# A change to a kernel

A Trainium2 kernel in raw Bass for eight cores. Each change is traced through the code before it is run; then its result is given, and at the end why.

## The inputs

From the reference program:

~~~python
kernel_name = 'mk_macaron_d1_jaxref_r4_af1aa5'
~~~

The reference program's inputs, by name, type and shape, before any split over the cores:

~~~text
L0_attn_x: float32 [16, 1024, 256]
L0_attn_norm_w: float32 [256]
L0_attn_w_in: float32 [256, 1024]
L0_attn_conv_w: float32 [512, 1, 4]
L0_attn_conv_b: float32 [512]
L0_attn_w_x: float32 [512, 48]
L0_attn_w_dt: float32 [16, 512]
L0_attn_b_dt: float32 [512]
L0_attn_A_log: float32 [512, 16]
L0_attn_D: float32 [512]
L0_attn_w_out: float32 [512, 256]
L0_ffn_w_gate: float32 [704, 256]
L0_ffn_w_up: float32 [704, 256]
L0_ffn_w_down: float32 [256, 704]
~~~

## The kernel

This version passes the check below. Parts that the changes do not touch are left out, as marked.

~~~python
import numpy as np
import concourse.bass as bass
from concourse import mybir
from contextlib import ExitStack
F32 = mybir.dt.float32
ALU = mybir.AluOpType
ACT = mybir.ActivationFunctionType
AX = mybir.AxisListType
P = 128
CORES = 8
SEQS, L, D = 2, 1024, 256
UT = 512
NU = SEQS * L // UT
PER_SEQ = L // UT
UK = UT // P
DI, NS, TAPS = 512, 16, 4
RANK = 16
FF = 704
BLK = 16
KD = D // P
ND = DI // P
FK = -(-FF // P)
BANK = 512
LN_EPS = 1e-5
RMS_EPS = 2.0 ** -23
KEPT = (0, 2)
POOL_BANKS, KEPT_BANKS, DECAY_BANKS, NKEPT = (0, 1, 2, 3), (4, 5), (6, 7), 2
BANKS_FOR = {'turn_h': (2, 3), 'gate': (0, 1), 'up': (0, 1), 'x_turn': (0, 1, 3), 'h_turn': (0, 1, 3), 'h_turn_rest': (0, 1, 3), 'down': (0, 1, 3), 'turn_in': (3,), 'project_in': (3,), 'project_x': (3,), 'turn_c': (3,), 'project_dt': (3,), 'skip': (3,), 'project_z': (3,), 'turn_y': (3,), 'project_out': (3,)}
NDEC, NST, NB = len(DECAY_BANKS), 3, 3
TO_STEP = float(2 ** 22)
LEAST = 1.25 * TO_STEP
# ... lines 32 to 39 left out
ENGINES = ("SP", "POOL", "ACT", "PE", "DVE")
# ... lines 41 to 55 left out
HOP_NS = {("ACT", "ACT"): 50, ("ACT", "DVE"): 142, ("ACT", "PE"): 270, ("ACT", "POOL"): 218, ("ACT", "SP"): 145,
          ("DVE", "ACT"): 128, ("DVE", "DVE"): 127, ("DVE", "PE"): 200, ("DVE", "POOL"): 155, ("DVE", "SP"): 120,
          ("PE", "ACT"): 197, ("PE", "DVE"): 197, ("PE", "PE"): 0, ("PE", "POOL"): 272, ("PE", "SP"): 200,
          ("POOL", "ACT"): 100, ("POOL", "DVE"): 167, ("POOL", "PE"): 200, ("POOL", "POOL"): 102, ("POOL", "SP"): 67,
          ("SP", "ACT"): 100, ("SP", "DVE"): 100, ("SP", "PE"): 100, ("SP", "POOL"): 100, ("SP", "SP"): 50}
CARRY_GROUPS = [range(0, NS // 2), range(NS // 2, NS)]
GROUPS = {(which, u): [range(UK)] for which in (FFN1, MIX, FFN2) for u in range(NU)}
GROUPS[MIX, 0] = [range(k, k + 1) for k in range(UK)]
GROUPS[FFN2, NU - 1] = [range(0, UK // 2), range(UK // 2, UK)]
BY_SCALAR = [(which, u) for which, u in GROUPS if u > 0 and which != FFN2 or u + 1 < NU and which == FFN2]
BY_VECTOR = [k for k in range(UK) if k not in KEPT]
CHUNK = FF // 2
# ... lines 68 to 81 left out
PORT_PARTS = {"scale", "divide", "add", "subtract"}
def schedule():
    steps, last_of, on_port, takes, leaves, spare = {}, {}, set(), {}, {}, set()
    def step(engine, ns, name, *args, after=(), follows=(), kind=None, lag=0, take=None, leave=None):
        key = (engine, name, *args)
        if engine == "POOL" and name != "load" or engine == "DVE" and (name in PORT_STEPS or PORT_PARTS.intersection(args)):
            on_port.add(key)
        kind = (engine, name, kind)
        before = {k: HOP_NS[k[0], engine] for k in after if not any(isinstance(n, int) and n < 0 for n in k)}
        if kind in last_of:
            before.setdefault(last_of[kind], 0)
        for k in follows:
            before.setdefault(k, 0)
        assert all(k in steps or k[1] in LATER for k in before), (key, before)
        last_of[kind] = key
        steps[key] = (ns, lag, before)
        if take:
            takes[key] = take
        if leave:
            leaves[key] = leave
    LATER = {"ffn_out", "h_turn", "x_turn", "h_step", "x_step", "project_out", "accumulate", "softplus", "keep_resid",
             "keep_out", "turn_y", "feed", "gate_up", "skip", "delta_u", "h_turn_rest", "down", "scan", "project_x"}
# ... lines 104 to 107 left out
    step("POOL", 1500, "load")
    for n, (w, tiles) in enumerate(WEIGHTS.items()):
        last_of_before = [("DVE", "weight", v, len(WEIGHTS[v]) - 1, "subtract") for v in list(WEIGHTS)[:n][-1:]]
        share = lambda ns, p: 70 + ns * (tiles[p][1] - tiles[p][0]) * (FF if w == "down" else D) // (FK * D)
        before = {p: [("SP", "load", w, p)] for p in range(len(tiles))}
# ... lines 113 to 119 left out
        for part in ("add", "subtract"):
# ... lines 121 to 123 left out
        for p in range(len(tiles)):
            step("POOL", share(2600, p), "weight", w, p, "rescale", after=[("DVE", "weight", w, p, "subtract")])
            step("PE", share(2300, p), "weight", w, p, "turn", after=[("POOL", "weight", w, p, "rescale"), ("POOL", "load")] +
                 [("ACT", "weight", "up", 1, "place")] * (w == "down"), kind="turn")
            step("ACT", share(1320, p), "weight", w, p, "place", after=[("PE", "weight", w, p, "turn")], kind="place")
    step("ACT", 200, "constants", after=[("SP", "load", "small")])
    step("DVE", 2580, "constants", after=[("ACT", "constants"), ("POOL", "load")])
    def statistics(which, u, g, after):
# ... lines 132 to 139 left out
        step("POOL", 1250 if (which, u) in BY_SCALAR else 1480, "stats", which, u, g, kind=kind, after=after)
    for i, (which, u, k) in enumerate(TILES):
# ... lines 142 to 150 left out
        x_step("ACT", 520, "norm", ("POOL", "stats", which, u, group_no), ("PE", "x_turn", i - 2))
        x_step("DVE", 340, "largest", ("ACT", "x_step", i, "norm"), x("scale", i - 1))
        x_step("DVE", 80, "scale", x("largest"), ("POOL", "x_step", i - 2, "rescale"))
# ... lines 154 to 156 left out
        x_step("DVE", 340, "add", ("ACT", "x_step", i, "size"))
        x_step("DVE", 340, "subtract", x("add"))
        x_step("POOL", 621, "rescale", x("subtract"))
        step("PE", 221, "x_turn", i, after=[("POOL", "x_step", i, "rescale"), ("PE", "gate_up", i - 1, GU_END)] +
             [("ACT", "weight", "gate", 1, "place")] * (i == 0), take=("x_turn", i))
        step("ACT", 312, "x_turn", i, after=[("PE", "x_turn", i)], leave=("x_turn", i))
        def h_step(engine, ns, part, *after, chunk=None, leave=None):
            step(engine, ns, "h_step", i, part, *(() if chunk is None else (chunk,)), kind=part, after=after, leave=leave)
        for piece, (c, up) in enumerate(GU_PIECES):
            step("PE", 1185, "gate_up", i, piece, take=("up" if up else "gate", i, c),
                 follows=[("PE", "h_turn_rest", i - 4)] * (i >= 4), after=[("ACT", "x_turn", i)] +
                 [("ACT", "weight", "up", 1, "place")] * (i == 0))
            if up:
                step("ACT", 393, "tanh_g", i, c, after=[("PE", "gate_up", i, piece - 1), h("subtract", i - 2)])
                h_step("DVE", 435, "silu", ("ACT", "tanh_g", i, c), chunk=c, leave=("gate", i, c))
                h_step("DVE", 435, "up", ("DVE", "h_step", i, "silu", c), ("PE", "gate_up", i, piece), chunk=c, leave=("up", i, c))
        h_step("DVE", 800, "largest", ("DVE", "h_step", i, "up", CHUNKS - 1), h("divide", i - 1))
        h_step("DVE", 100, "scale", h("largest"), ("POOL", "h_step", i - 2, "rescale"))
        h_step("DVE", 350, "inverse", h("scale"))
        h_step("DVE", 800, "divide", h("inverse"), ("PE", "h_turn_rest", i - 2))
        h_step("ACT", 718, "size", h("divide"))
        h_step("DVE", 800, "add", ("ACT", "h_step", i, "size"))
        h_step("DVE", 800, "subtract", h("add"))
        h_step("POOL", 1386, "rescale", h("subtract"))
        step("PE", 434, "h_turn", i, after=[("POOL", "h_step", i, "rescale"), ("PE", "down", i - 1, len(DOWN_PIECES) - 1)] +
# ... lines 182 to 188 stand in the diff
        if (which, u) == (FFN2, NU - 1):
            spare.update((name, i, *c) for name in ("x_turn", "gate", "up", "h_turn", "h_turn_rest", "down")
                         for c in ([(n,) for n in range(CHUNKS)] if name in ("gate", "up") else [()]))
        if which == FFN2:
            step("SP", 100, "ffn_out", i, after=[("DVE", "ffn_out", i)])
    uses, last_use, reads = {}, {}, {"ACT": 0, "DVE": 0}
    def use(name, *args, parts, readers, all_banks=False):
        key, reader = (name, *args), readers[-1][0]
        reads[reader] += 1
        uses[key] = (len(uses) + 1, reader, reads[reader])
        if all_banks:
            spare.add(key)
        for p, (ns, after) in enumerate(parts):
            step("PE", ns, name, *args, p, after=after, follows=[last_use["PE"]] if "PE" in last_use else [("ACT", "weight", "down", 0, "place")],
                 take=None if p else key)
            last_use["PE"] = before = ("PE", name, *args, p)
        for n, (engine, ns) in enumerate(readers):
            step(engine, ns, name, *args, after=[before], follows=[last_use[engine]] if engine in last_use else (),
                 leave=key if n == len(readers) - 1 else None)
            last_use[engine] = before = (engine, name, *args)
    def mixer_start(u):
        m = NS * u
        for g, group in enumerate(GROUPS[MIX, u]):
            statistics(MIX, u, g, [("DVE", "ffn_out", TILES.index((FFN1, u, group[-1])))] + [("DVE", "constants")] * (u == 0))
            for k in group:
                step("ACT", 493, "layer_norm", u, k, after=[("POOL", "stats", MIX, u, g), ("POOL", "keep_resid", u - 1),
# ... lines 215 to 217 left out
            step("POOL", 930, "rms_norm", u, g, after=[("ACT", "square", u, k)])
            step("ACT", 400 * len(group), "rms_norm", u, g, after=[("POOL", "rms_norm", u, g)])
        step("POOL", 2300, "keep_resid", u, after=[("ACT", "layer_norm", u, UK - 1)])
# ... lines 221 to 223 left out
        for d in range(ND):
            use("project_in", u, d, parts=[(1712, [sp(u - 1, 1), ("ACT", "turn_in", u, KD - 1)])], readers=[("ACT", 1200)],
# ... lines 226 to 229 left out
            step("DVE", 600, "act_u", u, d, after=[("ACT", "tanh_u", u, d), product(u - 1), ("ACT", "skip", u - 1, ND - 1)])
# ... lines 231 to 240 left out
        if u == 0:
            step("ACT", 1850, "log", u, "exp", after=[("ACT", "project_dt", u, ND - 1)])
            step("DVE", 1150, "softplus", u, "kept", after=[("ACT", "log", u, "exp"), ("POOL", "keep_resid", u)])
            step("DVE", 2200, "softplus", u, "lost", after=[("DVE", "softplus", u, "kept")])
            step("DVE", 2200, "softplus", u, "rest", after=[("DVE", "softplus", u, "lost")])
            for half in range(2):
                step("ACT", 2200 if half == 0 else 920, "log", u, half, after=[("ACT", "log", u, "exp")])
                step("DVE", 1140, "softplus", u, half, after=[("ACT", "log", u, half), ("DVE", "softplus", u, "rest")])
                step("DVE", 1140, "delta_u", u, half, after=[sp(u, half), ("DVE", "act_u", u, ND - 1)])
            step("DVE", 150, "clear_first", after=[("ACT", "project_dt", u, ND - 1)])
        else:
# ... lines 252 to 254 left out
            step("POOL", 9000, "softplus", u, 1, after=[("DVE", "softplus", u, 0)])
            step("POOL", 4500, "delta_u", u, after=[sp(u, 1), ("DVE", "act_u", u, ND - 1)])
        if u % PER_SEQ:
            step("DVE", 380, "first_decay", u, after=[sp(u, 1)])
            step("ACT", 250, "first_decay", u, after=[("DVE", "first_decay", u)])
            for g, group in enumerate(CARRY_GROUPS):
                step("POOL", 250, "first_state", u, g, after=[("ACT", "first_decay", u), ("ACT", "carry", m - NS + group[-1])])
        for d in range(ND):
            use("skip", u, d, parts=[(940, [])], readers=[("ACT", 480)])
    sp = lambda u, k: ("DVE" if u == 0 or k == 0 else "POOL", "softplus", u, k)
    product = lambda u, half=1: ("DVE", "delta_u", u, half) if u == 0 else ("POOL", "delta_u", u)
    def mixer_end(u):
        def gate(d):
            use("project_z", u, d, parts=[(1712, [sp(u, 1)] * (u + 1 == NU))], readers=[("ACT", 500), ("DVE", 600)], all_banks=u + 1 == NU)
        def gated(d):
            use("turn_y", u, d, parts=[(450, [("DVE", "accumulate", NS * (u + 1) - 1, UK - 1), ("DVE", "keep_out", u, KEPT[-1]),
                                              ("POOL", "keep_resid", min(u + 1, NU - 1))])],
                readers=[("DVE", 600)], all_banks=u + 1 == NU)
        if u + 1 < NU:
# ... lines 274 to 281 left out
        for k2 in range(UK // 2):
            use("project_out", u, k2, parts=[(1700, [("DVE", "turn_y", u, ND - 1)])] * 2, readers=[("DVE", 600)],
                all_banks=u + 1 == NU)
    def fetch(m):
        step("SP", 100, "b_fetch", m, after=[("POOL", "feed", m - NB, 1)] + [("SP", "b_out", m // NS)], lag=2300)
    def mixer_scan(u):
        for m in range(NS * u, NS * (u + 1)):
            n = m % NS
            if n >= NB:
                fetch(m)
            for half in range(2):
                step("POOL", 2350, "feed", m, half, after=[("SP", "b_fetch", m), product(u, half), ("PE", "turn_h", m - NST, UK - 1)] +
                     [("ACT", "carry", m - NST)] * ((m - NST) // NS % PER_SEQ + 1 < PER_SEQ))
                if u % PER_SEQ:
                    step("POOL", 200, "carry_in", m, half, after=[("POOL", "feed", m, half),
                                                                 ("POOL", "first_state", u, [n in g for g in CARRY_GROUPS].index(True))])
            for half in range(2):
# ... lines 299 to 310 stand in the diff
                    step("PE", 896, "keep", m, k, after=[("ACT", "accumulate", m, k)] + [("DVE", "keep_out", u - 1, k)] * (n == 0))
        for k in KEPT:
            step("DVE", 660, "keep_out", u, k, after=[("PE", "keep", NS * (u + 1) - 1, k)])
    reader = lambda k: "ACT" if k in KEPT else "DVE"
    mixer_start(0)
    for u in range(NU):
        mixer_scan(u)
        if u + 1 < NU:
            mixer_start(u + 1)
        mixer_end(u)
    nexts, needs = {k: [] for k in steps}, {k: [] for k in steps}
    for key, (_, _, before) in steps.items():
        for k, hop in before.items():
            delay = hop and hop + steps[k][1]
# ... lines 325 to 331 stand in the diff
        at, free = dict.fromkeys(steps, 0), dict.fromkeys(ENGINES, 0)
        waiting, starts, order = {e: [] for e in ENGINES}, {}, {e: [] for e in ENGINES}
        port_free, took = 0, {}
        for k in steps:
            if not missing[k]:
                waiting[k[0]].append((0, -rank[k], k))
        free_at, last_in, held = dict.fromkeys(range(8), 0), {}, {}
        free_at.update(dict.fromkeys(KEPT_BANKS + DECAY_BANKS, 0))
        def may_take(use):
            return range(8) if use in spare else BANKS_FOR.get(use[0], POOL_BANKS)
        def ready(c):
            if banks is not None and c[2] in takes:
                return max(c[0], min(free_at[b] for b in may_take(takes[c[2]])))
            return max(c[0], port_free) if c[2] in on_port else c[0]
        while len(starts) < len(steps):
# ... lines 347 to 353 left out
            took[key] = (clock.run(starts[key], ns) - starts[key] if clock else ns * pace) if e == "PE" else ns
# ... lines 355 to 357 left out
            if banks is not None:
# ... lines 359 to 364 left out
                if left:
                    for b in (held.pop(left),) if left in held else RELEASED[key]:
                        free_at[b], last_in[b] = free[e] + HOP_NS[e, "PE"], key
                if key[1] == "clear_first":
                    free_at.update(dict.fromkeys(KEPT_BANKS + DECAY_BANKS, float("inf")))
            order[e].append(key[1:])
            for k, delay in nexts[key]:
                at[k] = max(at[k], free[e] + delay)
                missing[k] -= 1
                if not missing[k]:
                    waiting[k[0]].append((at[k], -rank[k], k))
        return {k: starts[k] + took[k] for k in steps}, order
    def replay(order, banks, phase, seed):
# ... lines 378 to 380 left out
        after_bank = {key: [(banks[use][1], HOP_NS[banks[use][1][0], "PE"])] for key, use in takes.items() if banks[use][1]}
        clock, port_free, free = Clock(phase), 0, dict.fromkeys(ENGINES, 0)
        queues = {e: [(e, *k) for k in order[e]] for e in ENGINES}
        at, ends = dict.fromkeys(ENGINES, 0), {}
        def ready(e):
            if at[e] == len(queues[e]):
                return None
            key, when = queues[e][at[e]], free[e]
# ... lines 389 to 394 left out
        while len(ends) < len(steps):
            _, when, e = min((max(t, port_free) if queues[e][at[e]] in on_port else t, t, e) for e, t in heads.items() if t is not None)
            key = queues[e][at[e]]
            when = max(when, port_free) if key in on_port else when
            ends[key] = free[e] = clock.run(when, steps[key][0]) if e == "PE" else when + off[key] * steps[key][0]
            if key in on_port:
                port_free = free[e]
            at[e] += 1
            heads[e] = ready(e)
            heads.update({o: ready(o) for o, t in heads.items() if t is None})
        return max(ends.values())
    plans = []
    for pace in PACES_BACK:
        rank, banks = dict.fromkeys(steps, 0), {}
        for _ in range(ROUNDS):
            edges = {k: list(v) for k, v in nexts.items()}, {k: list(v) for k, v in needs.items()}
            for key, use in takes.items():
                if use in banks and banks[use][1]:
                    left, hop = banks[use][1], HOP_NS[banks[use][1][0], "PE"]
# ... lines 414 to 422 left out
def take(order, parts):
# ... lines 424 to 426 left out
def macaron_kernel(nc, x, norm_w, w_in, conv_w, conv_b, w_x, w_dt, b_dt, a_log, d_skip, w_out,
                   w_gate, w_up, w_down, out):
    with ExitStack() as ctx:
        sb = lambda name, shape, dt=F32: ctx.enter_context(nc.sbuf_tensor(name, shape, dt))
        tokens = sb("tokens", [P, NU * UK, D])
# ... lines 432 to 444 left out
        state = sb("state", [P, NST, ND, UT])
# ... lines 446 to 449 left out
        b_rows = nc.dram_tensor("b_rows", (NU, NS, UT), F32, kind="Internal").ap()
# ... lines 451 to 474 left out
        mv = sb("mv", [P, 3, NU, UK, 2])
        rstd = sb("rstd", [P, 3, NU, UK])
# ... lines 477 to 480 left out
        ps = ctx.enter_context(nc.psum_tensor("ps", [P, 8 * BANK], F32))
        bank = lambda k, n=1: ps[:, k * BANK:(k + n) * BANK]
        decay = bank(DECAY_BANKS[0], NDEC).rearrange("p (b t) -> p b t", t=BANK)
        names = """x_in_0 x_in_1 x_in_2 x_in_3 stored loaded gate_in_0 gate_in_1 up_in_0 up_in_1 down_in_0 rows_cleared ident_done
# ... lines 485 to 487 left out
            du_done b_out b_in_0 b_in_1 b_in_2 cleared first_arg first_exp first_done fed drive_done decay_done scan_done carry_done hT_ps y_acc
# ... lines 489 to 491 left out
        S = {n: ctx.enter_context(nc.semaphore(n)) for n in names}
        V, A, G, T = nc.vector, nc.scalar, nc.gpsimd, nc.tensor
        flat = lambda ap: ap.rearrange("p a b -> p (a b)")
        unit = lambda u: tokens[:, u * UK:(u + 1) * UK, :]
        xl = flat(xl_xn_f[:, 0:2, :]).rearrange("p (k d) -> p k d", d=D)
        xn = flat(xl_xn_f[:, 2:4, :]).rearrange("p (k d) -> p k d", d=D)
        fused = xl_xn_f
        z_of = lambda u, d: z_sb[:, d % 2, :] if u + 1 < NU else conv[:, d, :]
# ... lines 500 to 503 left out
        raws = {"gate": flat(delta[:, 0])[:, 0:FG], "up": flat(du[:, 0])[:, 0:FG], "down": flat(y[:, 0])[:, 0:FD]}
        w_tile = lambda name, i: raws[name][:, i * D:(i + 1) * D]
        mag_w = flat(state[:, 0])[:, 0:FG]
        WB = FG // BLK
        abs_w, scale_w, inv_w = ({name: flat(state[:, 1])[:, (3 * n + k) * WB:(3 * n + k + 1) * WB] for k, name in enumerate(raws)}
                                 for n in range(3))
        GU_W = {"gate": (0, 0, 0.5 * UNSCALE), "up": (4, FF, UNSCALE)}
        DOWN_AT = 4
        def grid_ops(src, dst, mag, absmax, scale, inv, n):
            return dict(
                largest=lambda: V.tensor_reduce(absmax, blocks(src), AX.X, ALU.max, apply_absolute_value=True),
                scale=lambda: V.tensor_scalar(scale, absmax, SIXTH_UP, TINY, ALU.mult, ALU.max),
                inverse=lambda: V.reciprocal(inv, scale),
                divide=lambda: V.tensor_tensor(blocks(dst), blocks(src), spread(inv, P, n), ALU.mult),
                add=lambda: V.scalar_tensor_tensor(dst, mag, LEAST, dst, ALU.max, ALU.add),
                subtract=lambda: V.scalar_tensor_tensor(dst, mag, LEAST, dst, ALU.max, ALU.subtract),
# ... lines 520 to 529 left out
        in_piece = lambda ap, name, p: ap[:, slice(*piece_at[name, p])]
# ... lines 531 to 544 left out
        freed = lambda *use: (S["read_by_" + uses[use][1]], uses[use][2])
        bank_of = lambda *use: bank(banks[use][0])
        def last_read_in(bank):
            engine, name, *at = bank
            if name == "accumulate":
                return sums(*at)
            if name == "x_turn":
                return S["xqT_sb"], at[0] + 1
            if name == "h_step":
                return S["silu_done" if at[1] == "silu" else "h_done"], CHUNKS * at[0] + at[2] + 1
            if name in ("h_turn", "h_turn_rest"):
                return S["hqT_sb"], 2 * at[0] + 1 + (name == "h_turn_rest")
# ... lines 557 to 563 stand in the diff
        SP_RESTS = 3
        delta_no = lambda u, half=1: half + 1 if u == 0 else u + 2
        SMALL = 5 + ND
        seq_start = lambda u: u % PER_SEQ == 0
        seq_goes_on = lambda u: u % PER_SEQ + 1 < PER_SEQ
        def sums(m, k):
            if k in KEPT:
                return S["kept_read"], len(KEPT) * m + KEPT.index(k) + 1
            return S["y_acc"], len(BY_VECTOR) * m + BY_VECTOR.index(k) + 1
        def carry_no(m):
            u, n = divmod(m, NS)
            return (u // PER_SEQ * (PER_SEQ - 1) + u % PER_SEQ) * NS + n + 1
        def fed_no(m, half):
            u, n = divmod(m, NS)
            return 2 * (u // PER_SEQ * NS + n) + half + 1
# ... lines 579 to 581 left out
        with nc.Block() as block:
            @block.sync
            def _(sp):
                def load(what, piece=None):
                    def feed_forward(name, w):
                        first, end = WEIGHTS[name][piece]
                        full = min(end, n_full)
                        sp.dma_start(raws[name][:, first * D:full * D].rearrange("p (i k) -> p i k", k=D),
                                     w[first * P:full * P, :].rearrange("(i p) k -> p i k", p=P))\
                            .then_inc(S[f"{name}_in_{piece}"], 16)
                        if end > n_full:
                            sp.dma_start(w_tile(name, n_full)[0:rest, :], w[n_full * P:FF, :])\
                                .then_inc(S[f"{name}_in_{piece}"], 16)
                    def tokens_in(u):
                        b, at = u // PER_SEQ, u % PER_SEQ * UT
                        sp.dma_start(unit(u), x[b, at:at + UT, :].rearrange("(t p) d -> p t d", p=P))\
                            .then_inc(S[f"x_in_{u}"], 16)
                    def small(dst, src, **kw):
                        sp.dma_start(dst, src, **kw).then_inc(S["loaded"], 16)
# ... lines 601 to 603 left out
                    elif what == "down":
                        sp.dma_start(raws["down"].rearrange("p (i k) -> p i k", k=FF),
# ... lines 606 to 619 left out
                def b_out(u):
                    sp.wait_ge(*freed("project_x", u))
                    sp.dma_start(b_rows[u], xd[ROW_B:ROW_B + NS, :]).then_inc(S["b_out"], 16)
                def b_fetch(m):
                    if m % NS == 0:
                        sp.wait_ge(S["b_out"], 16 * (m // NS + 1))
                    if m >= NB:
                        sp.wait_ge(S["drive_done"], 2 * (m - NB + 1))
                    sp.dma_start(b_sb[:, m % NB, :], b_rows[m // NS, m % NS].partition_broadcast(P))\
                        .then_inc(b_in(m)[0], 16)
                def ffn_out(i):
                    which, u, k = TILES[i]
                    if which == FFN2:
                        sp.wait_ge(S["ffn_done"], i + 1)
                        b, at = u // PER_SEQ, u % PER_SEQ * UT + k * P
                        sp.dma_start(out[b, at:at + P, :], unit(u)[:, k, :]).then_inc(S["stored"], 16)
                take(order["SP"], dict(load=load, b_out=b_out, b_fetch=b_fetch, ffn_out=ffn_out))
                sp.wait_ge(S["stored"], 16 * NU * UK)
            @block.gpsimd
            def _(g):
# ... lines 640 to 649 left out
                def weight(name, p, part):
                    if part == "rescale":
                        g.wait_ge(S["weights_q"], piece_steps[name, p, "subtract"])
                        raw, scale = in_piece(raws[name], name, p), scales_of(scale_w[name], name, p)
                        G.tensor_tensor(blocks(raw), blocks(raw), spread(scale, P, scale.shape[-1]), ALU.mult)\
                            .then_inc(S["weights_scaled"], 1)
                def stats(which, u, group):
                    k = GROUPS[which, u][group]
                    no, of, k = norm_no(which, u, k[0]), norm_of(which), slice(k[0], k[-1] + 1)
                    mean, variance = mv[:, which, u, k, 0], mv[:, which, u, k, 1]
                    if (which, u) in BY_SCALAR:
                        g.wait_ge(S["stat_sums"], sums_no[which, u, group, 1])
                        G.tensor_scalar(variance, variance, 1.0 / D, LN_EPS, ALU.mult, ALU.add)\
                            .then_inc(S["rstd_done_" + of], 1)
                    else:
                        g.wait_ge(S["stats_done_" + of], stats_no(which, u, group) + 1)
                        G.tensor_scalar(mean, mean, -1.0, None, ALU.mult)
                        G.tensor_scalar(variance, variance, LN_EPS, None, ALU.add)\
                            .then_inc(S["rstd_done_" + of], 1)
                    g.wait_ge(S["rstd_done_" + of], 3 * no + 1)
                    G.tensor_tensor(rstd[:, which, u, k], variance, m_half[:, k], ALU.pow)\
                        .then_inc(S["rstd_done_" + of], 1)
                    g.wait_ge(S["rstd_done_" + of], 3 * no + 2)
                    G.tensor_tensor(mean, mean, rstd[:, which, u, k], ALU.mult)\
                        .then_inc(S["rstd_done_" + of], 1)
                def rms_norm(u, group):
                    k = GROUPS[MIX, u][group]
                    no, k = norm_no(MIX, u, k[0]), slice(k[0], k[-1] + 1)
                    g.wait_ge(S["sq_done"], UK * u + k.stop)
                    G.tensor_scalar(rrms[:, k], ssq[:, k], 1.0 / D, RMS_EPS, ALU.mult, ALU.add)\
# ... lines 680 to 682 left out
                def keep_resid(u):
                    g.wait_ge(S["xl_done"], UK * (u + 1))
                    G.tensor_tensor(unit(u), unit(u), xl, ALU.add).then_inc(S["resid_done"], 1)
# ... lines 686 to 692 left out
                def delta_u(u, half=None):
# ... lines 694 to 697 left out
                    G.tensor_tensor(du[:, u % 2], delta[:, u % 2], u_act[:, :, :], ALU.mult).then_inc(S["du_done"], 1)
                def feed(m, half):
                    u, of = m // NS, slice(half * ND // 2, (half + 1) * ND // 2)
                    g.wait_ge(S["du_done"], delta_no(u, half))
                    if half == 0:
                        g.wait_ge(*b_in(m))
                        if m >= NST:
                            g.wait_ge(S["hT_ps"], UK * (m - NST + 1))
                            if seq_goes_on((m - NST) // NS):
                                g.wait_ge(S["carry_done"], carry_no(m - NST))
                    ins = G.tensor_tensor(state[:, m % NST, of, :], du[:, u % 2, of, :],
                                          b_sb[:, m % NB, :].unsqueeze(1).to_broadcast([P, ND // 2, UT]), ALU.mult)
                    if seq_start(u):
                        ins.then_inc(S["drive_done"], 1)
                    else:
                        ins.then_inc(S["fed"], 1)
                def first_state_of(u, group):
                    ns = slice(CARRY_GROUPS[group][0], CARRY_GROUPS[group][-1] + 1)
                    g.wait_ge(S["first_exp"], u // PER_SEQ + 1)
# ... lines 717 to 719 left out
                def carry_in(m, half):
                    u, n = divmod(m, NS)
                    of = slice(half * ND // 2, (half + 1) * ND // 2)
                    g.wait_ge(S["fed"], fed_no(m, half))
                    g.wait_ge(S["first_done"], len(CARRY_GROUPS) * (u // PER_SEQ) + [n in r for r in CARRY_GROUPS].index(True) + 1)
                    at_first = state[:, m % NST, of, 0:1]
                    G.tensor_tensor(at_first, at_first, first_decay[:, of, n:n + 1], ALU.add).then_inc(S["drive_done"], 1)
# ... lines 727 to 732 left out
                def h_step(i, part):
                    hq = hq2[:, i % 2, :]
                    if part == "rescale":
                        g.wait_ge(S["h_rounded"], i + 1)
                        G.tensor_tensor(blocks(hq), blocks(hq), spread(h_scale[:, i % 2, :], P, HB), ALU.mult)\
                            .then_inc(S["hq_done"], 1)
                take(order["POOL"], dict(load=load, weight=weight, stats=stats, rms_norm=rms_norm, keep_resid=keep_resid,
                                 softplus=softplus, delta_u=delta_u, feed=feed, first_state=first_state_of, carry_in=carry_in,
                                 x_step=x_step, h_step=h_step))
            @block.scalar
            def _(a):
                def weight(name, p, part):
# ... lines 745 to 750 left out
                    elif part == "place":
# ... lines 752 to 760 left out
                        else:
                            at, to, factor = GU_W[name]
                            lo, hi = (min(tile * P, FF) for tile in WEIGHTS[name][p])
                            for c in range(KD):
                                A.activation(wgu[:, c, to + lo:to + hi], ps[:, (at + 2 * c) * BANK + lo:(at + 2 * c) * BANK + hi],
# ... lines 766 to 812 left out
                def project_in(u, d):
                    if d == 0:
                        if u:
                            a.wait_ge(S["delta_done"], delta_no(u - 1))
                        A.activation(conv_in[:, :, 0:TAPS - 1], halo[:, u % PER_SEQ], ACT.Copy)
# ... lines 818 to 826 left out
                def project_x(u):
# ... lines 828 to 830 left out
                    if seq_goes_on(u):
                        A.activation(halo[:, u % PER_SEQ + 1], conv_in[:, :, UT:], ACT.Copy)
# ... lines 833 to 844 left out
                def log(u, part=None):
# ... lines 846 to 848 left out
                    if part != "exp":
                        of = slice(0, ND) if part is None else slice(part * ND // 2, (part + 1) * ND // 2)
                        a.wait_ge(S["e_done"], u + 1)
                        A.activation(ln_sb[:, of, :], e_sb[:, of, :], ACT.Ln, bias=1.0).then_inc(S["ln_done"], 1)
                def skip(u, d):
                    a.wait_ge(*filled("skip", u, d))
                    A.activation(y[:, u % 2, :, d * P:(d + 1) * P], bank_of("skip", u, d).rearrange("p (k d) -> p k d", d=P), ACT.Copy)\
                        .then_inc(S["read_by_ACT"], 1)
                def decay_of(m, d):
                    u, n, c = m // NS, m % NS, ND * m + d
                    if n == 0:
                        a.wait_ge(S["delta_done"], delta_no(u, d * 2 // ND))
# ... lines 861 to 867 stand in the diff
                    a.wait_ge(S["first_arg"], u // PER_SEQ + 1)
# ... lines 869 to 875 stand in the diff
                    u, n = divmod(m, NS)
                    if k in KEPT:
                        a.wait_ge(S["hT_ps"], UK * m + k + 1)
                        if n == 0:
                            a.wait_ge(*freed("turn_c", u))
                        no = kept_no(m, k)
                        if no >= NKEPT:
                            a.wait_ge(S["kept_sum"], no - NKEPT + 1)
                        A.activation(kept[:, no % NKEPT, :], bank_of("turn_h", m, k), ACT.Copy, scale=csb[:, u % 2, k, NS + n:NS + n + 1])\
                            .then_inc(S["kept_read"], 1)
                def project_z(u, d):
                    a.wait_ge(*filled("project_z", u, d))
                    if u + 1 == NU:
# ... lines 889 to 917 left out
                def h_turn(i):
                    a.wait_ge(S["hqT_ps"], 2 * i + 1)
                    A.activation(hqT[:, 0:4, :].rearrange("p c t -> p (c t)"), bank_of("h_turn", i), ACT.Copy)\
                        .then_inc(S["hqT_sb"], 1)
                def h_turn_rest(i):
                    a.wait_ge(S["hqT_ps"], 2 * i + 2)
                    turned_rest = bank_of("h_turn_rest", i)
                    A.activation(hqT[:, 4, :], turned_rest[:, 0:P], ACT.Copy)
                    A.activation(hqT[0:rest, 5, :], turned_rest[0:rest, P:2 * P], ACT.Copy).then_inc(S["hqT_sb"], 1)
                take(order["ACT"], dict(weight=weight, constants=constants, stats=stats, layer_norm=layer_norm,
                                 square=square, rms_norm=rms_norm, turn_in=turn_in, project_in=project_in, tanh_u=tanh_u, project_x=project_x, turn_c=turn_c,
                                 project_dt=project_dt, log=log, skip=skip, decay=decay_of, first_decay=first_decay_of, carry=carry,
                                 accumulate=accumulate, project_z=project_z, x_step=x_step, h_step=h_step,
                                 x_turn=x_turn, tanh_g=tanh_g,
                                 h_turn=h_turn, h_turn_rest=h_turn_rest))
            @block.tensor
            def _(t):
# ... lines 935 to 988 left out
                    last.then_inc(S["bank_full"], 1)
                def project_dt(u, d, _):
                    bank_is_free("project_dt", u, d)
                    T.matmul(bank_of("project_dt", u, d), wdt[ROW_DT:ROW_DT + RANK, d * P:(d + 1) * P], xd[ROW_DT:ROW_DT + RANK, :],
                             start=True, stop=True).then_inc(S["bank_full"], 1)
                def skip(u, d, _):
                    bank_is_free("skip", u, d)
                    for k in range(UK):
                        last = T.matmul(bank_of("skip", u, d)[:, k * P:(k + 1) * P], u_act[:, d, k * P:(k + 1) * P],
                                        skip_diag[:, d, :], start=True, stop=True)
                    last.then_inc(S["bank_full"], 1)
                def turn_h(m, k):
# ... lines 1001 to 1007 stand in the diff
                def keep(m, k):
                    u, n = divmod(m, NS)
                    at, no = KEPT.index(k), kept_no(m, k)
                    t.wait_ge(S["kept_read"], no + 1)
                    if n == 0 and u:
                        t.wait_ge(S["kept_out"], len(KEPT) * (u - 1) + at + 1)
                    T.matmul(bank(KEPT_BANKS[at]), ident[:, :], kept[:, no % NKEPT, :], start=(n == 0), stop=(n == NS - 1))\
                        .then_inc(S["kept_sum"], 1)
                def project_z(u, d, _):
                    bank_is_free("project_z", u, d)
                    for c in range(KD):
                        last = T.matmul(bank_of("project_z", u, d), win[:, c, DI + d * P:DI + (d + 1) * P], xnT[:, u % 2, c, :],
# ... lines 1020 to 1048 left out
                def gate_up(i, k):
# ... lines 1050 to 1055 left out
                    at = up * FF + chunk * CHUNK
                    for c in range(KD):
                        last = T.matmul(bank_of(*product)[:, 0:CHUNK], xqT[:, c, :], wgu[:, c, at:at + CHUNK],
                                        start=(c == 0), stop=(c == KD - 1))
                    last.then_inc(S["gu_done" if up else "gate_done"], 1)
                def h_turn(i):
                    t.wait_ge(S["hq_done"], i + 1)
                    bank_is_free("h_turn", i)
                    hq = hq2[:, i % 2, :]
                    for c in range(4):
                        last = T.transpose(bank_of("h_turn", i)[:, c * P:(c + 1) * P], hq[:, c * P:(c + 1) * P], ident[:, :])
                    last.then_inc(S["hqT_ps"], 1)
                def h_turn_rest(i):
                    bank_is_free("h_turn_rest", i)
                    hq = hq2[:, i % 2, :]
                    T.transpose(bank_of("h_turn_rest", i)[:, 0:P], hq[:, 4 * P:5 * P], ident[:, :])
                    T.transpose(bank_of("h_turn_rest", i)[0:rest, P:2 * P], hq[:, 5 * P:FF], ident[:, :]).then_inc(S["hqT_ps"], 1)
# ... lines 1073 to 1084 left out
                take(order["PE"], dict(weight=weight, turn_in=turn_in, project_in=project_in, project_x=project_x,
                                 turn_c=turn_c, project_dt=project_dt, skip=skip, turn_h=turn_h, keep=keep,
                                 project_z=project_z, turn_y=turn_y, project_out=project_out, x_turn=x_turn,
                                 gate_up=gate_up, h_turn=h_turn, h_turn_rest=h_turn_rest, down=down))
            @block.vector
            def _(v):
# ... lines 1091 to 1094 left out
                def weight(name, p, part):
# ... lines 1096 to 1103 left out
                    elif part == "add":
# ... lines 1105 to 1108 left out
                def constants():
                    v.wait_ge(S["loaded"], 16 * n_loads[0])
                    chain("small_done", V.tensor_scalar(cw[:, :, :], cw[:, :, :], 0.5, None, ALU.mult))
                    chain("small_done", V.tensor_scalar(cb[:, :], cb[:, :], 0.5, None, ALU.mult))
                    chain("small_done", V.tensor_scalar(win[:, :, DI:2 * DI], win[:, :, DI:2 * DI], 0.5, None, ALU.mult))
                    chain("small_done", V.tensor_scalar(bdt[:, :], bdt[:, :], 2.0, None, ALU.mult))
                    v.wait_ge(S["ident_done"], 2)
                    for d in range(ND):
                        chain("small_done", V.tensor_scalar(skip_diag[:, d, :], ident[:, :], dsk[:, d:d + 1], None,
                                                            ALU.mult))
                    v.wait_ge(S["small_a"], 1)
                    chain("small_done", V.tensor_scalar(a_neg[:, :, :], a_neg[:, :, :], -1.0, None, ALU.mult))
                def stats(which, u, group):
                    tiles = GROUPS[which, u][group]
                    no, of = stats_no(which, u, group), norm_of(which)
# ... lines 1124 to 1129 left out
                    if no:
                        v.wait_ge(S["stats_done_" + of], no)
                    raw = st[:, int(which == MIX)]
                    for k in tiles:
                        last = V.bn_stats(raw[:, k, :], unit(u)[:, k, :])
                    chain("stat_step", last)
                    v.wait_ge(S["stat_step"], counts["stat_step"])
                    for k in tiles:
                        last = V.bn_aggr(mv[:, which, u, k, :], raw[:, k, :])
                    last.then_inc(S["stats_done_" + of], 1)
                def tap(u, d, j):
# ... lines 1141 to 1144 left out
                    ins = V.scalar_tensor_tensor(conv[:, d, :], conv_in[:, d, TAPS - 1 - j:TAPS - 1 - j + UT],
                                                 cw[:, d, TAPS - 1 - j:TAPS - j], conv[:, d, :], ALU.mult, ALU.add)
# ... lines 1147 to 1150 left out
                def act_u(u, d):
                    v.wait_ge(S["tanh_u_done"], ND * u + d + 1)
                    if d == 0 and u:
                        v.wait_ge(S["du_done"], delta_no(u - 1))
                        v.wait_ge(*freed("skip", u - 1, ND - 1))
                    V.scalar_tensor_tensor(u_act[:, d, :], tanh_u_sb[:, d % 2, :], 1.0, conv[:, d, :],
                                           ALU.add, ALU.mult).then_inc(S["u_done"], 1)
                def softplus(u, part):
                    lost = xl_xn_f[:, :, :]
                    if part == "log":
                        v.wait_ge(S["ln_done"], u + 2)
                        chain("sp_step", V.tensor_tensor(delta[:, u % 2], delta[:, u % 2], ln_sb[:, :, :], ALU.add))
                    elif u and part == 0:
                        v.wait_ge(S["sp_step"], counts["sp_step"])
                        chain("sp_step", V.tensor_scalar(ln_sb[:, :, :], e_sb, 1.0, -1.0, ALU.add, ALU.add))
                    elif part == "kept":
                        v.wait_ge(S["resid_done"], 1)
                        v.wait_ge(S["e_done"], 1)
                        V.tensor_scalar(lost, e_sb, 1.0, -1.0, ALU.add, ALU.add).then_inc(S["sp_rest"], 1)
                    elif part == "lost":
                        v.wait_ge(S["sp_rest"], 1)
                        V.tensor_tensor(lost, e_sb, lost, ALU.subtract).then_inc(S["sp_rest"], 1)
                    elif part == "rest":
                        v.wait_ge(S["sp_rest"], 2)
                        V.tensor_tensor(delta[:, 0], delta[:, 0], lost, ALU.add).then_inc(S["sp_rest"], 1)
                    elif u == 0:
                        of = slice(part * ND // 2, (part + 1) * ND // 2)
                        v.wait_ge(S["ln_done"], part + 1)
                        v.wait_ge(S["sp_rest"], SP_RESTS)
                        V.tensor_tensor(delta[:, 0, of], delta[:, 0, of], ln_sb[:, of, :], ALU.add).then_inc(S["delta_done"], 1)
                def delta_u(u, half=None):
                    if u == 0:
                        of = slice(half * ND // 2, (half + 1) * ND // 2)
# ... lines 1184 to 1195 stand in the diff
                def first_decay_of(u):
                    v.wait_ge(S["delta_done"], delta_no(u))
                    V.tensor_tensor(first_decay[:, :, :], a_neg[:, :, :],
                                    delta[:, u % 2, :, 0:1].to_broadcast([P, ND, NS]), ALU.mult).then_inc(S["first_arg"], 1)
                def accumulate(m, k):
                    if k in KEPT:
                        return
                    u, n = divmod(m, NS)
                    v.wait_ge(S["hT_ps"], UK * m + k + 1)
                    if n == 0:
                        v.wait_ge(*freed("skip", u, ND - 1))
                    else:
                        v.wait_ge(*sums(m - 1, k))
                    V.scalar_tensor_tensor(y[:, u % 2, k, :], bank_of("turn_h", m, k), csb[:, u % 2, k, NS + n:NS + n + 1],
                                           y[:, u % 2, k, :], ALU.mult, ALU.add).then_inc(S["y_acc"], 1)
                def keep_out(u, k):
                    at = KEPT.index(k)
                    v.wait_ge(S["kept_sum"], len(KEPT) * (NS * (u + 1) - 1) + at + 1)
                    V.tensor_tensor(y[:, u % 2, k, :], y[:, u % 2, k, :], bank(KEPT_BANKS[at]), ALU.add)\
                        .then_inc(S["kept_out"], 1)
                def project_z(u, d):
                    v.wait_ge(S["tanh_z_done"], ND * u + d + 1)
                    V.scalar_tensor_tensor(z_of(u, d), z_of(u, d), 1.0, bank_of("project_z", u, d), ALU.add, ALU.mult)\
                        .then_inc(S["read_by_DVE"], 1)
                def turn_y(u, d):
                    if d == 0:
                        v.wait_ge(S["resid_done"], min(u + 2, NU))
                    v.wait_ge(*freed("project_z", u, d))
                    v.wait_ge(*filled("turn_y", u, d))
                    V.tensor_tensor(fused[:, d, :], z_of(u, d), bank_of("turn_y", u, d), ALU.mult).then_inc(S["read_by_DVE"], 1)
                def project_out(u, k2):
                    v.wait_ge(S["resid_done"], u + 1)
                    v.wait_ge(*filled("project_out", u, k2))
                    pair = flat(unit(u)[:, 2 * k2:2 * k2 + 2, :])
                    V.tensor_tensor(pair, pair, bank_of("project_out", u, k2), ALU.add).then_inc(S["read_by_DVE"], 1)
                def x_step(i, part):
# ... lines 1232 to 1239 left out
                    elif part == "add":
# ... lines 1241 to 1254 left out
                def h_step(i, part, chunk=None):
                    hq, hm = hq2[:, i % 2, :], hm2[:, i % 2, :]
                    ops = grid_ops(hm, hq, hm, h_abs[:, :], h_scale[:, i % 2, :], h_abs[:, :], HB)
                    of = None if chunk is None else slice(chunk * CHUNK, (chunk + 1) * CHUNK)
                    if part == "silu":
                        v.wait_ge(S["tanh_g_done"], CHUNKS * i + chunk + 1)
                        V.scalar_tensor_tensor(hm[:, of], hm[:, of], 1.0, bank_of("gate", i, chunk)[:, 0:CHUNK], ALU.add, ALU.mult)\
                            .then_inc(S["silu_done"], 1)
                    elif part == "up":
                        v.wait_ge(S["silu_done"], CHUNKS * i + chunk + 1)
                        v.wait_ge(S["gu_done"], CHUNKS * i + chunk + 1)
                        V.tensor_tensor(hm[:, of], hm[:, of], bank_of("up", i, chunk)[:, 0:CHUNK], ALU.mult).then_inc(S["h_done"], 1)
                    elif part in ops:
# ... lines 1268 to 1272 left out
                        elif part == "add":
# ... lines 1274 to 1287 left out
                def ffn_out(i):
                    which, u, k = TILES[i]
                    v.wait_ge(S["down_ps"], i + 1)
                    V.scalar_tensor_tensor(unit(u)[:, k, :], bank_of("down", i)[:, 0:D], 0.5, unit(u)[:, k, :],
                                           ALU.mult, ALU.add).then_inc(S["ffn_done"], 1)
                take(order["DVE"], dict(weight=weight, constants=constants, stats=stats, tap=tap, act_u=act_u,
                                 softplus=softplus, delta_u=delta_u, scan=scan, clear_first=clear_first,
# ... lines 1295 to 1316 left out
~~~

## The check

Each version is built for the chip and then run in the instruction-level simulator with its race detector on. The run must end, and the outputs must be finite and agree with the reference within bounds. A version can fail by a data race, a semaphore race, a deadlock, NaN or inf, wrong values, a read of memory that it has not written, or a refusal by the build. The simulator fills memory that was never written with NaN and refuses most reads of bytes that still belong to an earlier tile.

## Change 1, to the kernel above

~~~diff
--- before.py
+++ after.py
@@ -182,7 +182,7 @@
              [("ACT", "weight", "down", 0, "place")] * (i == 0), take=("h_turn", i))
         step("ACT", 525, "h_turn", i, after=[("PE", "h_turn", i)], leave=("h_turn", i))
         step("PE", 220, "h_turn_rest", i, follows=[("PE", "h_turn", i)], take=("h_turn_rest", i))
-        step("ACT", 360, "h_turn_rest", i, after=[("PE", "h_turn_rest", i)], leave=("h_turn_rest", i))
+        step("ACT", 360, "h_turn_rest", i, after=[("PE", "h_turn_rest", i)], follows=[("ACT", "h_turn", i)], leave=("h_turn_rest", i))
         for piece in range(len(DOWN_PIECES)):
             step("PE", 1330, "down", i, piece, after=[("ACT", "h_turn_rest", i)], take=None if piece else ("down", i))
         step("DVE", 340, "ffn_out", i, after=[("PE", "down", i, len(DOWN_PIECES) - 1)], leave=("down", i))
@@ -299,12 +299,12 @@
                 for d in range(half * ND // 2, (half + 1) * ND // 2):
                     c = ND * m + d - NDEC
                     step("ACT", 613, "decay", m, d,
-                         after=[sp(u, half if u == 0 else 1), ("DVE", "scan", c // ND, c % ND), ("DVE", "clear_first")])
-                    step("DVE", 1130, "scan", m, d, after=[("ACT", "decay", m, d), ("POOL", "carry_in" if u % PER_SEQ else "feed", m, half)])
+                         after=[sp(u, half if u == 0 else 1), ("DVE", "scan", c // ND, c % ND * 2 // ND), ("DVE", "clear_first")])
+                step("DVE", 2210, "scan", m, half, after=[("ACT", "decay", m, d), ("POOL", "carry_in" if u % PER_SEQ else "feed", m, half)])
             if u % PER_SEQ + 1 < PER_SEQ:
-                step("ACT", 100, "carry", m, after=[("DVE", "scan", m, ND - 1)])
+                step("ACT", 100, "carry", m, after=[("DVE", "scan", m, 1)])
             for k in range(UK):
-                step("PE", 470, "turn_h", m, k, after=[("DVE", "scan", m, ND - 1)] + [("ACT", "skip", u, ND - 1)] * (n == 0), take=("turn_h", m, k))
+                step("PE", 470, "turn_h", m, k, after=[("DVE", "scan", m, 1)] + [("ACT", "skip", u, ND - 1)] * (n == 0), take=("turn_h", m, k))
                 step(reader(k), 570 if k in KEPT else 663, "accumulate", m, k, leave=("turn_h", m, k),
                      after=[("PE", "turn_h", m, k), ("ACT", "skip", u, ND - 1)] + ([("PE", "keep", *kept_use(kept_no(m, k) - NKEPT))] if k in KEPT else []))
                 if k in KEPT:
@@ -325,7 +325,7 @@
             nexts[k].append((key, delay))
             needs[key].append((k, delay))
     RELEASED = {("DVE", "keep_out", NU - 1, k): (b,) for k, b in zip(KEPT, KEPT_BANKS)}
-    RELEASED.update({("DVE", "scan", NS * NU - 1, d): (DECAY_BANKS[(ND * (NS * NU - 1) + d) % NDEC],) for d in range(ND - NDEC, ND)})
+    RELEASED.update({("DVE", "scan", NS * NU - 1, 1): DECAY_BANKS})
     RELEASES = {k: k for k in RELEASED}
     def plan(nexts, needs, rank, pace, clock=None, banks=None):
         missing = {k: len(needs[k]) for k in steps}
@@ -557,7 +557,7 @@
             if name == "ffn_out":
                 return S["ffn_done"], at[0] + 1
             if name == "scan":
-                return S["scan_done"], ND * at[0] + at[1] + 1
+                return S["scan_done"], 2 * at[0] + at[1] + 1
             if name == "keep_out":
                 return S["kept_out"], len(KEPT) * at[0] + KEPT.index(at[1]) + 1
             return freed(name, *at)
@@ -861,7 +861,7 @@
                     if c == 0:
                         a.wait_ge(S["cleared"], 1)
                     if c >= NDEC:
-                        a.wait_ge(S["scan_done"], c - NDEC + 1)
+                        a.wait_ge(S["scan_done"], (c - NDEC) * 2 // ND + 1)
                     A.activation(decay[:, c % NDEC, 1:], delta[:, u % 2, d, 1:], ACT.Exp, scale=a_neg[:, d, n:n + 1])\
                         .then_inc(S["decay_done"], 1)
                 def first_decay_of(u):
@@ -869,7 +869,7 @@
                     A.activation(first_decay[:, :, :], first_decay[:, :, :], ACT.Exp).then_inc(S["first_exp"], 1)
                 def carry(m):
                     n = m % NS
-                    a.wait_ge(S["scan_done"], ND * (m + 1))
+                    a.wait_ge(S["scan_done"], 2 * (m + 1))
                     A.activation(carry_sb[:, :, n:n + 1], state[:, m % NST, :, UT - 1:], ACT.Copy)\
                         .then_inc(S["carry_done"], 1)
                 def accumulate(m, k):
@@ -1001,7 +1001,7 @@
                     bank_is_free("turn_h", m, k)
                     for d in range(ND):
                         if k == 0:
-                            t.wait_ge(S["scan_done"], ND * m + d + 1)
+                            t.wait_ge(S["scan_done"], 2 * m + d * 2 // ND + 1)
                         last = T.transpose(bank_of("turn_h", m, k)[:, d * P:(d + 1) * P],
                                            state[:, m % NST, d, k * P:(k + 1) * P], ident[:, :])
                     last.then_inc(S["hT_ps"], 1)
@@ -1184,12 +1184,14 @@
                         v.wait_ge(S["delta_done"], half + 1)
                         v.wait_ge(S["u_done"], ND)
                         V.tensor_tensor(du[:, 0, of], delta[:, 0, of], u_act[:, of, :], ALU.mult).then_inc(S["du_done"], 1)
-                def scan(m, d):
-                    c = ND * m + d
-                    v.wait_ge(S["decay_done"], c + 1)
-                    v.wait_ge(S["drive_done"], 2 * m + d * 2 // ND + 1)
-                    V.tensor_tensor_scan(state[:, m % NST, d, :], decay[:, c % NDEC, :], state[:, m % NST, d, :], 0.0,
-                                         ALU.mult, ALU.add).then_inc(S["scan_done"], 1)
+                def scan(m, half):
+                    of = slice(half * ND // 2, (half + 1) * ND // 2)
+                    at = (ND * m + half * ND // 2) % NDEC
+                    v.wait_ge(S["decay_done"], ND * m + of.stop)
+                    v.wait_ge(S["drive_done"], 2 * m + half + 1)
+                    V.tensor_tensor_scan(flat(state[:, m % NST, of, :]), flat(decay[:, at:at + ND // 2, :]),
+                                         flat(state[:, m % NST, of, :]), 0.0, ALU.mult, ALU.add)\
+                        .then_inc(S["scan_done"], 1)
                 def clear_first():
                     v.wait_ge(*freed("project_dt", 0, ND - 1))
                     V.memset(decay[:, :, 0:1], 0.0).then_inc(S["cleared"], 1)
~~~

### Trace

1. The diff in order.
 - `h_turn_rest` on ACT gains `follows=[("ACT", "h_turn", i)]`: a planning edge, touching `hqT` and `hqT_sb`.
 - Decay, scan, carry and turn_h steps: a scan is keyed `(m, half)` instead of `(m, d)`, at 2210 ns.
 - `RELEASED`: the last scan releases both `DECAY_BANKS` (6, 7).
 - `last_read_in`: scan count becomes `2 * at[0] + at[1] + 1`.
 - `decay_of`: the `scan_done` wait becomes `(c - NDEC) * 2 // ND + 1`.
 - `carry`: waits for `2 * (m + 1)`.
 - `turn_h` on PE: waits for `2 * m + d * 2 // ND + 1`.
 - `scan(m, half)`: one `tensor_tensor_scan` over two d rows, PSUM `decay` and SBUF `state`, one increment.

2. Constants: ND = DI // P = 4, NDEC = 2, NS = 16, NU = 4, NST = 3, UT = BANK = 512. There are 64 values of m, hence 128 scans and 256 decays. `scan_done` ends at 128, `decay_done` at 256.

3. The h_turn_rest edge. ACT `h_turn` waits for `hqT_ps` 2i+1 and `h_turn_rest` for 2i+2; both increment `hqT_sb`. `last_read_in` gives `2 * at[0] + 1 + (name == "h_turn_rest")`, a count that needs h_turn before h_turn_rest. The new edge enforces just that. Can it form a cycle? ACT h_turn depends on PE h_turn alone, and PE h_turn_rest already follows PE h_turn. No path runs from h_turn_rest i back to h_turn i. Closed.

4. Decay step keys. For m=0, d=0: c = -2, the key is (-1, 1), and the negative filter drops it. d=1: c = -1, dropped. m=0, d=2: c=0, key (0, 0). d=3: c=1, 1*2//4 = 0, key (0, 0). m=1, d=0: c=2, key (0, 1); d=1: c=3, 6//4 = 1, key (0, 1). m=63, d=3: c=253, 253//4 = 63, 253%4 = 1, key (63, 0). All exist: the scan step sits after the inner d loop but inside the half loop, so scan (m, 0) is recorded before decay (m, 2).

5. The scan step names `("ACT", "decay", m, d)` after the loop, so d is 1 for half 0 and 3 for half 1, the last decay of each half. The kind chain orders decays one behind another, so both are covered. The POOL edge uses the same `half`.

6. Do run-time waits match for `decay`? Slot c % 2:
 - c=2 rewrites slot 0 and waits for scan_done 0*2//4+1 = 1; scan (0,0) read c=0 and 1.
 - c=3 rewrites slot 1 and waits for 1*2//4+1 = 1, the same scan.
 - c=4 waits for 2*2//4+1 = 2, scan (0,1), the reader of c=2 and 3. c=5: 3*2//4+1 = 2.
 - c=130 (m=32, d=2): 128*2//4+1 = 65, scan (32,0).
 - c=255: 253*2//4+1 = 127, scan (63,0).
Each slot is rewritten only after its reader has completed.

7. The scan's own waits. `decay_done` is `ND * m + of.stop`: m=0 half 0 gives 2, half 1 gives 4; m=63 half 1 gives 256. ACT is strict FIFO by the Trainium skill's PSUM page and raises this once per decay, so 2 means c=0 and 1 are written. `drive_done` is 2m+half+1: 1, 2, ..., 128, matching one increment per `feed` half or, in odd units, per `carry_in` half. Could the cycle close on itself? decay c=2 needs scan 1, scan 1 needs decays 0 and 1, which need no scan. Scan 2 needs decays 2 and 3, which need scan 1. The dependency goes strictly backwards.

8. PSUM collisions. The new instruction reads banks 6 and 7 together, while previously ACT could fill one bank as DVE read the other. The Trainium skill's PSUM page makes any two engines in one bank and quadrant an error. From steps 6 and 7: both decays are complete before a scan starts, and neither next decay starts before it completes. No overlap remains; the cost is only time.

9. Which slots? `at = (ND * m + half * ND // 2) % NDEC` is (4m + 2*half) % 2 = 0 always, so `decay[:, 0:2, :]`. Even c sits in slot 0 and matches d=0 or 2; odd c sits in slot 1 and matches d=1 or 3. The state rows `of` are 0:2 or 2:4 in the same order. Both views flatten to [P, 1024] contiguous: 4096 bytes of PSUM from bank 6, and two adjacent state rows.

10. Does the recurrence leak from row d to row d+1? Element 512 multiplies the last state of the first row by decay[:, 1, 0]. `clear_first` does `V.memset(decay[:, :, 0:1], 0.0)` over both slots, and every decay writes only `decay[:, c % NDEC, 1:]`. So the product is 0 times a finite state, and the row starts as the drive alone. The old form likewise used initial 0.0 and the column 0 zero. In odd units `carry_in` adds the carried term to `state[..., of, 0:1]`, for both d of the half, before drive_done rises. That term survives since the scan adds it at column 0.

11. Who orders the memset before the first scan? Decay c=0 waits for `cleared` 1, and the scan waits for `decay_done` 2. Does anything write column 0 later, while scans remain? The planner puts both banks at infinity at `clear_first`, until RELEASED frees them at key ("DVE","scan",63,1).

12. Operand legality. The scan has one PSUM tensor input and one SBUF input, both fp32, with the output in SBUF, so the one-PSUM-input rule holds. There are not two SBUF tensor inputs, so the quadrant hang does not apply. On spanning two banks, the Trainium skill's advanced page says TRN2 allows reading several PSUM banks with one instruction; the one-bank limit is for matmul. In place, output and second input are the identical pattern, and with a PSUM operand no two-port mode splits it.

13. Release. `DECAY_BANKS` is a tuple, and the loop `for b in ... RELEASED[key]` iterates it, marking both banks. A later taker waits through `last_read_in`: 2*63+1+1 = 128, the final count. The scan reads both banks, so one key is right for both.

14. Readers of state. PE turn_h at k=0: d=0 and 1 wait for 2m+1, d=2 and 3 for 2m+2; at m=63, d=3: 128. Later k follow on the PE queue. ACT carry waits for 2(m+1), both halves; its step edge is (m, 1). Reuse of slot m % 3 by `feed` still needs `hT_ps` and, where the sequence goes on, `carry_done`, and these in turn follow the scans. Feed half 1 stands behind half 0's waits in the POOL chain.

15. Any stale count? The printed users of `scan_done` are decay, carry, turn_h and last_read_in, all converted. Left-out lines (833 to 844 among them) might name it too; nothing printed shows a leftover. The scan wrapper is reached with key (m, half), two arguments, and the function takes two.

16. Replanning. Longer scans change queue orders and bank choices. Static waits still correspond to edges: scan to decay, turn_h and carry, and decay to scan. The count-based `hqT_sb` order, which a new plan could disturb, is now pinned by step 3's edge. Accumulates, keeps and reads are chained by kind or by `use`.

17. Weighing. No printed fault stands. The riskiest new access is the two-bank read of decay: `a.wait_ge(S["scan_done"], (c - NDEC) * 2 // ND + 1)` together with `v.wait_ge(S["decay_done"], ND * m + of.stop)` closes it, and the row seam is closed by the cleared column 0. The remaining risk lies in the left-out lines and the changed plan. The forecast is a pass.

Verdict before the run: it passes the check (chance of passing: 86 in 100).

### Result

The version passed the check. It also gave the right result on a Trainium2 chip.

## Why change 1 passed

A near version failed with a data race:

~~~text
PsumBankConflict: PSUM bank conflict (core 0): PE WRITE(ps) and the earlier Activation READ(ps) both use PSUM bank 1, partitions 0-31, and nothing orders them: the earlier instruction is Activation instruction #63 and engine PE is only synchronized with Activation instructions through #62.
Prior Instruction I-1301 : ACT Activation wait:S[hqT_ps]>=1 out=[dt.float32@hqT_set:[[768, 128], [1, 512]]] in=[dt.float32@ps_set+512:[[4096, 128], [1, 512]], 0, 1, 0] func=ActivationFunctionType.Copy  update:S[hqT_sb]++1
[cut]
~~~

From that version to this one:

~~~diff
--- before.py
+++ after.py
@@ -183,5 +183,5 @@
         step("ACT", 525, "h_turn", i, after=[("PE", "h_turn", i)], leave=("h_turn", i))
         step("PE", 220, "h_turn_rest", i, follows=[("PE", "h_turn", i)], take=("h_turn_rest", i))
-        step("ACT", 360, "h_turn_rest", i, after=[("PE", "h_turn_rest", i)], leave=("h_turn_rest", i))
+        step("ACT", 360, "h_turn_rest", i, after=[("PE", "h_turn_rest", i)], follows=[("ACT", "h_turn", i)], leave=("h_turn_rest", i))
         for piece in range(len(DOWN_PIECES)):
             step("PE", 1330, "down", i, piece, after=[("ACT", "h_turn_rest", i)], take=None if piece else ("down", i))
~~~

The weakest place is a count that assumes an order only the planner keeps. `last_read_in` maps a bank last used by h_turn or h_turn_rest to `S["hqT_sb"], 2 * at[0] + 1 + (name == "h_turn_rest")`. That number means "h_turn i has been read" only if ACT runs `h_turn` i before `h_turn_rest` i. The two ACT bodies wait for `hqT_ps` 2i+1 and 2i+2, and neither waits for the other, so a plan may swap them.

The near version lacks `follows=[("ACT", "h_turn", i)]`. Its message shows PE writing bank 1 after the Activation read that waits `hqT_ps`>=1, the h_turn copy of i = 0. That read is instruction #63, while PE is synchronized only through #62. Likely #62 is the `h_turn_rest` copy, whose increment met the count of 1 first. The added edge puts h_turn ahead in ACT's order, and the count names the right read again.

The scan change holds beside it. Decay c waits for `(c - NDEC) * 2 // ND + 1`, the scan that read its slot. The scan waits for `ND * m + of.stop` decays, so banks 6 and 7 are never shared in time. `V.memset(decay[:, :, 0:1], 0.0)` cuts the recurrence between the two joined rows.

The trace in hindsight. The forecast was right. Step 3 decided it: it tied the `2 * at[0] + 1 + (name == "h_turn_rest")` count to ACT's order and found that the new edge enforces it, the place the near version's message shows. Steps 6, 7, 9 and 10 closed the merged scan; recounted, c=130 gives 65, c=255 gives 127, and the last scan gives 128. Step 3 is loose where it says that ACT h_turn depends on PE h_turn alone: `step` also chains it by kind behind ACT h_turn i-1, which adds no path back from h_turn_rest i. Step 15 left open whether an unprinted line still counts `scan_done` the old way; the simulator pass shows no fault from one. The chip's right result settles the two-bank read of step 12 for this kernel on trn2. Step 16 spoke of the replanned queues in general without tracing one.

To carry over. When changed step costs or granularity let a planner reorder queues, check each semaphore count that stands for one particular reader: where the count assumes an order of two instructions raising the same semaphore on one engine, that order must be enforced between them.
